# A change to a kernel

A Trainium2 kernel in Tile for eight cores. Each change is traced through the code before it is run; then its result is given, and at the end why.

## The inputs

From the reference program:

~~~python
kernel_name = 'mk_flamingo_gated_d1_seqx_r8_330a80'
~~~

The reference program's inputs, by name, type and shape, before any split over the cores:

~~~text
x: bfloat16 [8, 128, 128]
ctx_1024: bfloat16 [8, 128, 128]
g_xattn: bfloat16 [1]
g_ffn: bfloat16 [1]
L0_xattn_Wq: bfloat16 [128, 128]
L0_xattn_Wk: bfloat16 [128, 128]
L0_xattn_Wv: bfloat16 [128, 128]
L0_xattn_Wo: bfloat16 [128, 128]
L0_ffn_ln_gamma: bfloat16 [128]
L0_ffn_ln_beta: bfloat16 [128]
L0_ffn_router_w: bfloat16 [8, 128]
L0_ffn_gate_up_w: bfloat16 [8, 768, 128]
L0_ffn_down_w: bfloat16 [8, 128, 384]
L0_ffn_shared_gate_up_w: bfloat16 [256, 128]
L0_ffn_shared_down_w: bfloat16 [128, 128]
~~~

## The kernel

This version passes the check below.

~~~python
import concourse.bass as bass
import concourse.tile as tile
from concourse import mybir
from concourse.libnrt import (
    PhysicalAddress,
    get_dma_mask_from_physical,
    logical_to_physical_core_id,
)
F32 = mybir.dt.float32
F32R = mybir.dt.float32r
BF16 = mybir.dt.bfloat16
U32 = mybir.dt.uint32
ACT = mybir.ActivationFunctionType
ALU = mybir.AluOpType
AX = mybir.AxisListType
B = 8
S = 128
D = 128
E = 8
EPS = 1e-5
NEG = -1e9
SCALE = 8 ** -0.5
def input_shard_spec():
    return {
        "x": (("core_a", "core_b", "hbm"), None, None),
        "ctx_1024": (("core_a", "core_b", "hbm"), None, None),
    }
def kernel(tc: tile.TileContext, ins: dict, outs: list) -> None:
    nc = tc.nc
    out = outs[0]
    s, g, sp = nc.scalar, nc.gpsimd, nc.sync
    with tc.sbuf_pool(name="cst", bufs=1) as cst, tc.psum_pool(name="ps", bufs=1) as ps:
        open_ = {}
        def close(i):
            open_.pop(i)[0].__exit__(None, None, None)
        def swap(i, name):
            if i in open_:
                close(i)
            cm = tc.psum_pool(name=name, bufs=1, side=("left", "right")[i])
            open_[i] = (cm, cm.__enter__())
        def bank(tag, shape, dt, name):
            pool = open_[int(tag[1]) // 2][1] if tag[0] == "A" else ps
            return pool.tile(shape, dt, name=name, tag=tag)
        def sb(shape, dt, name):
            return cst.tile(shape, dt, name=name)
        GROUPS = ((1, 2, 3, 4), (5, 6, 7))
        recv = [sb([32 * len(rs), 512], BF16, f"recv{i}") for i, rs in enumerate(GROUPS)]
        mine = sb([128, 128], BF16, "mine")
        with tc.manual_schedule():
            _compute(tc, ins, nc, bank, swap, sb, mine)
        close(0)
        close(1)
        arrived = [tc.alloc_semaphore(f"arrived{i}") for i in range(2)]
        gathered = [tc.alloc_semaphore(f"gathered{i}") for i in range(2)]
        sent = tc.alloc_semaphore("sent")
        with tc.tile_critical(done={(gathered[0], 1): [recv[0]], (gathered[1], 1): [recv[1], mine]}):
            for arm in g.switch_core_id(n=128):
                rank = arm.logical % 8
                root = PhysicalAddress.from_phys(
                    logical_to_physical_core_id(arm.logical - rank, arm.node_id_4), arm.pa.node_id)
                total = [0, 0]
                for i, rs in enumerate(GROUPS):
                    for k, r in enumerate(rs):
                        src = PhysicalAddress.from_phys(
                            logical_to_physical_core_id(arm.logical - rank + r, arm.node_id_4), arm.pa.node_id)
                        m = get_dma_mask_from_physical(src.phys, root.phys)
                        total[i] += 4 * m.bit_count()
                        if r == rank:
                            for a in range(4):
                                g.remote_dma(
                                    recv[i][32 * k:32 * k + 32, 128 * a:128 * a + 128], mine[32 * a:32 * a + 32, :],
                                    remote_sem=arrived[i], local_sem=sent,
                                    pid=root.pnc, routing_id=root.rid, dma_engine_mask=m)
                            for t, sem in zip(recv, gathered):
                                g.memset(t[:].bitcast(F32), 0.0).then_inc(sem, 1)
                            g.wait_ge(sent, 4 * m.bit_count())
                if rank == 0:
                    for i in range(2):
                        g.wait_ge(arrived[i], total[i])
                        g.nop().then_inc(gathered[i], 1)
        s.dma_start(out=out[0].rearrange("(p a) d -> a p d", a=4), in_=mine[:])
        for i, rs in enumerate(GROUPS):
            sp.dma_start(out=out[rs[0]:rs[-1] + 1].rearrange("r (p a) d -> (r p) (a d)", a=4), in_=recv[i][:])
def _compute(tc, ins, nc, bank, swap, sb, mine):
    v, s, g, pe, sp = nc.vector, nc.scalar, nc.gpsimd, nc.tensor, nc.sync
    x_sb = sb([128, 128], BF16, "x_sb")
    ctx_sb = sb([128, 128], BF16, "ctx_sb")
    wq = sb([128, 128], BF16, "wq")
    wk_ = sb([128, 128], BF16, "wk_")
    wv = sb([128, 128], BF16, "wv")
    wo = sb([128, 128], BF16, "wo")
    rw = sb([8, 128], BF16, "rw")
    vecs = sb([128, 4], BF16, "vecs")
    gb = sb([128, 128], BF16, "gb")
    brow = sb([1, 128], BF16, "brow")
    sp.dma_start(out=x_sb[:], in_=ins["x"][0])
    s.dma_start(out=ctx_sb[:], in_=ins["ctx_1024"][0])
    s.preload_act_table_set("natural_log_exp_and_others")
    s.dma_start(out=rw[:], in_=ins["L0_ffn_router_w"][:, :])
    sp.dma_start(out=wk_[:], in_=ins["L0_xattn_Wk"][:, :])
    sp.dma_start(out=wv[:], in_=ins["L0_xattn_Wv"][:, :])
    with nc.allow_non_contiguous_dma(reason="per-partition vectors"):
        sp.dma_start(out=vecs[:, 0:1], in_=ins["L0_ffn_ln_gamma"][:].unsqueeze(1))
    dif = sb([128, 128], F32, "dif")
    g.iota(dif[:], pattern=[[1, 128]], base=0, channel_multiplier=-1, allow_small_or_imprecise_dtypes=True)
    vxp = sb([128, 2, 8, 160], BF16, "vxp")
    g.memset(vxp[:].bitcast(F32)[:, :, 0:4, :], 0.0)
    g.dma_start(out=wq[:], in_=ins["L0_xattn_Wq"][:, :])
    with nc.allow_non_contiguous_dma(reason="per-partition vectors"):
        g.dma_start(out=vecs[:, 2:3], in_=ins["g_xattn"][:].partition_broadcast(128))
        g.dma_start(out=vecs[:, 3:4], in_=ins["g_ffn"][:].partition_broadcast(128))
        g.dma_start(out=wo[:], in_=ins["L0_xattn_Wo"][:, :])
        g.dma_start(out=vecs[:, 1:2], in_=ins["L0_ffn_ln_beta"][:].unsqueeze(1))
    guT = sb([128, 1, 6144], BF16, "guT")
    sguT = sb([128, 1, 256], BF16, "sguT")
    dnT = sb([128, 3, 1024], BF16, "dnT")
    sdnT = sb([128, 1, 128], BF16, "sdnT")
    gu = ins["L0_ffn_gate_up_w"][:, :, :].rearrange("e f d -> (e f) d")
    dn = ins["L0_ffn_down_w"][:, :, :].rearrange("e d f -> (e d) f")
    for kind, i in (("h", 0), ("g", 0), ("d", 0), ("g", 2), ("g", 3), ("d", 1), ("s", 0)):
        if kind == "g":
            n = 2 if i == 0 else 1
            sp.dma_start_transpose(
                out=guT[:, :, 1536 * i:1536 * (i + n)], in_=gu[1536 * i:1536 * (i + n), :])
        elif kind == "d":
            sp.dma_start_transpose(out=dnT[:, :, 512 * i:512 * i + 512], in_=dn[512 * i:512 * i + 512, :])
        elif kind == "h":
            sp.dma_start_transpose(out=sguT[:], in_=ins["L0_ffn_shared_gate_up_w"][:, :])
        else:
            sp.dma_start_transpose(out=sdnT[:], in_=ins["L0_ffn_shared_down_w"][:, :])
    st = sb([128, 9], F32, "st")
    ident = sb([128, 128], BF16, "ident")
    neg_ident = sb([128, 128], BF16, "neg_ident")
    perm = sb([128, 128], BF16, "perm")
    perm_c = sb([128, 128], BF16, "perm_c")
    mask_qk = sb([128, 128], BF16, "mask_qk")
    mask_kq = sb([128, 3, 64], BF16, "mask_kq")
    sel = sb([128, 4], F32, "sel")
    vf = sb([128, 6, 4, 8], F32, "vf")
    ones_e = sb([128, 3, 4, 32], BF16, "ones_e")
    ones_r = sb([1, 128], BF16, "ones_r")
    oner = sb([1, 128], F32, "oner")
    epsr = sb([1, 1], F32, "epsr")
    xw = sb([128, 400], F32R, "xw")
    v.memset(st[:, 6:8], 0.0)
    v.memset(st[:, 8:9], 128.0 * EPS)
    v.memset(ones_r[:], 1.0)
    v.memset(oner[:], 1.0)
    v.memset(epsr[:], (128.0 * EPS * EPS / (1.0 + EPS)) ** 0.5)
    dif_c = dif[:].rearrange("k (h p a) -> k h a p", h=2, a=4)
    v.tensor_scalar(
        out=perm_c[:].rearrange("k (h a p) -> k h a p", h=2, a=4), in0=dif_c, scalar1=0.0, scalar2=None,
        op0=ALU.is_equal)
    v.tensor_scalar(out=mask_qk[:], in0=dif[:], scalar1=0.0, scalar2=NEG, op0=ALU.is_gt, op1=ALU.mult)
    v.tensor_scalar(out=ident[:], in0=dif[:], scalar1=0.0, scalar2=None, op0=ALU.is_equal)
    for r, b0, b1, h in ((slice(0, 128), 1, 3, 1), (slice(0, 64), 0, 1, 0), (slice(64, 128), 0, 1, 1)):
        v.tensor_scalar(
            out=mask_kq[r, b0:b1].rearrange("k b (a p) -> k b a p", a=4),
            in0=dif_c[r, h].unsqueeze(1).to_broadcast([r.stop - r.start, b1 - b0, 4, 16]),
            scalar1=0.0, scalar2=NEG, op0=ALU.is_lt, op1=ALU.mult)
    v.tensor_scalar(out=neg_ident[:], in0=ident[:], scalar1=-1.0, scalar2=None, op0=ALU.mult)
    v.tensor_scalar(out=xw[:, 0:128], in0=ident[:], scalar1=-1.0 / 128, scalar2=None, op0=ALU.add)
    v.tensor_reduce(
        out=sel[:].unsqueeze(2), in_=ident[:].rearrange("p (g j c) -> p j g c", g=4, j=4),
        axis=AX.XY, op=ALU.max)
    v.memset(ones_e[:], 0.0)
    for b in range(4):
        for i, r in enumerate((slice(0, 128), slice(0, 64), slice(64, 128))):
            v.memset(ones_e[r, i, b, 8 * b:8 * b + 8], 1.0)
    swap(0, "psa0")
    swap(1, "psa1")
    sps = [bank(f"A{2 * i}", [128, 2, 512], F32, f"sps{i}") for i in range(2)]
    def se(gi, n=1):
        t = sps[gi // 2][:, :, 0:128].rearrange("p g (j k) -> p g j k", j=2)
        return t if n == 2 else t[:, gi % 2]
    def sl(gi):
        return sps[gi // 2][:, gi % 2, 128:384].rearrange("p (j k) -> p j k", j=2)
    for gi in range(4):
        for hf in (0, 64):
            pe.matmul(
                se(gi)[hf:hf + 64], lhsT=perm_c[:, 0:64], rhs=mask_qk[:, 0:64].unsqueeze(1).to_broadcast([128, 2, 64]),
                start=True, stop=False, tile_position=(0, hf))
        for hf in (0, 64):
            pe.matmul(
                sl(gi)[hf:hf + 64], lhsT=perm_c[:, 64:128],
                rhs=mask_qk[:].unsqueeze(1).to_broadcast([128, 2, 128]), start=False, stop=False,
                tile_position=(0, hf))
    tl = {}
    TL_BANK = {0: "B2", 1: "B0", 2: "B1", 3: "B3"}
    def st_mask(gi):
        tl[gi] = bank(TL_BANK[gi], [128, 2, 3, 64], F32, f"tl{gi}")
        b = 1 if gi == 3 else 0
        pe.matmul(
            tl[gi][:, :, b:3], lhsT=ident[:], rhs=mask_kq[:, b:3].unsqueeze(1).to_broadcast([128, 2, 3 - b, 64]),
            start=True, stop=False)
    def keep_warm(t, n):
        for _ in range(n):
            pe.matmul(t[:, 0, :], lhsT=ident[:], rhs=mask_qk[:], start=True, stop=True)
    pk = bank("B3", [128, 4, 128], F32, "pk")
    keep_warm(pk, 4)
    pc = bank("B0", [128, 128], BF16, "pc")
    pw = bank("B2", [128, 128], BF16, "pw")
    pwq = bank("B1", [128, 128], BF16, "pwq")
    mv = sb([128, 2], F32, "mv")
    rstd = sb([128, 1], F32, "rstd")
    xn = sb([128, 128], BF16, "xn")
    cT = sb([128, 192], BF16, "cT")
    wkT = sb([128, 128], BF16, "wkT")
    wqT = sb([128, 128], BF16, "wqT")
    wvT = sb([128, 128], BF16, "wvT")
    wo_p = sb([128, 128], F32R, "wo_p")
    ow = sb([128, 392], F32R, "ow")
    rwT = sb([128, 8], F32R, "rwT")
    rwTg = sb([128, 8], F32R, "rwTg")
    betb = sb([128, 128], F32R, "betb")
    xnT = sb([128, 128], BF16, "xnT")
    kx = sb([128, 4, 128], BF16, "kx")
    qT = sb([128, 128], BF16, "qT")
    tg = sb([128, 2], F32, "tg")
    v.bn_stats(out=st[:, 0:6], in_=x_sb[:])
    v.bn_aggr(out=mv[:], in_=st[:])
    v.memset(vxp[:, 0, 4:8, :], 0.0)
    v.tensor_scalar(
        out=perm[:].rearrange("k (a p) -> k a p", a=4), in0=dif[:].rearrange("k (p a) -> k a p", a=4),
        scalar1=0.0, scalar2=None, op0=ALU.is_equal)
    s.activation(out=rstd[:], in_=mv[:, 1:2], func=ACT.Ln)
    s.activation(out=rstd[:], in_=rstd[:], func=ACT.Exp, scale=-0.5)
    pe.transpose(pc[:], ctx_sb[:], ident[:])
    v.tensor_copy(out=cT[:, 0:128], in_=pc[:])
    v.tensor_scalar(out=xn[:], in0=x_sb[:], scalar1=mv[:, 0:1], scalar2=rstd[:], op0=ALU.subtract, op1=ALU.mult)
    v.memset(vxp[:, 1, 4:8, :], 0.0)
    g.tensor_copy(out=cT[:, 128:192], in_=cT[:, 0:64])
    with nc.allow_non_contiguous_dma(reason="per-partition vectors"):
        g.dma_start(out=gb[:], in_=ins["L0_ffn_ln_gamma"][:].partition_broadcast(128))
        g.dma_start(out=brow[:], in_=ins["L0_ffn_ln_beta"][:].unsqueeze(0))
    io = sb([128, 8], F32, "io")
    g.iota(io[:], pattern=[[1, 8]], base=0, channel_multiplier=0, allow_small_or_imprecise_dtypes=True)
    g.tensor_copy(out=xw[:, 136:264], in_=ident[:])
    g.remote_dma_hostgen_rebase()
    keep_warm(pk, 1)
    pe.transpose(pw[:], wk_[:], ident[:])
    s.copy(out=wkT[:], in_=pw[:])
    pe.transpose(pwq[:], wq[:], ident[:])
    s.copy(out=wqT[:], in_=pwq[:])
    keep_warm(pk, 2)
    pxn = bank("B0", [128, 128], F32, "pxn")
    pe.matmul(pxn[:], lhsT=xn[:], rhs=perm_c[:], start=True, stop=True)
    pe.matmul(pk[:, 0, :], lhsT=wkT[:], rhs=cT[:, 0:128], start=True, stop=True)
    s.copy(out=xnT[:], in_=pxn[:])
    prw = bank("B2", [128, 8], F32, "prw")
    pe.matmul(prw[:], lhsT=rw[:], rhs=ident[0:8, 0:8], start=True, stop=True)
    s.copy(out=rwT[:], in_=prw[:])
    v.tensor_tensor(
        out=kx[:],
        in0=pk[:, 0, :].unsqueeze(1).to_broadcast([128, 4, 128]),
        in1=sel[:].unsqueeze(2).to_broadcast([128, 4, 128]),
        op=ALU.mult,
    )
    s.activation(out=tg[:], in_=vecs[:, 2:4], func=ACT.Exp, scale=2.0)
    pwv = bank("B1", [128, 128], BF16, "pwv")
    pe.transpose(pwv[:], wv[:], ident[:])
    s.copy(out=wvT[:], in_=pwv[:])
    pq = bank("B0", [128, 128], F32, "pq")
    pe.matmul(pq[:], lhsT=wqT[:], rhs=xnT[:], start=True, stop=True)
    s.copy(out=qT[:], in_=pq[:])
    st_mask(0)
    kxe = sb([128, 2, 2, 64], BF16, "kxe")
    v.tensor_scalar(out=tg[:], in0=tg[:], scalar1=1.0, scalar2=None, op0=ALU.add)
    v.tensor_copy(out=kxe[:], in_=kx[:, :, 0:64].rearrange("p (i j) k -> p j i k", i=2))
    v.reciprocal(out=tg[:], in_=tg[:])
    v.tensor_scalar(out=tg[:], in0=tg[:], scalar1=-2.0, scalar2=1.0, op0=ALU.mult, op1=ALU.add)
    wvj = wvT[:].rearrange("d (g j c) -> d j g c", g=4, j=4)
    pv_ = bank("B1", [128, 6, 4, 8], F32, "pv_")
    pe.matmul(pv_[:, 0:4], lhsT=cT[:, 0:128], rhs=wvj, start=True, stop=True)
    pe.matmul(pv_[:, 4:6], lhsT=cT[:, 64:192], rhs=wvj[:, 2:4], start=True, stop=True)
    s.copy(out=vf[:], in_=pv_[:])
    s.activation(
        out=wo_p[:].rearrange("p (j g c) -> p j g c", g=4, j=4),
        in_=wo[:].rearrange("p (g j c) -> p j g c", g=4, j=4), func=ACT.Copy, scale=tg[:, 0:1])
    vs = vxp[:].rearrange("p i j (g c) -> p i j g c", c=40)[:, :, :, :, 0:8]
    lo_, up_ = slice(0, 64), slice(64, 128)
    g.tensor_tensor(out=rwTg[:], in0=rwT[:], in1=vecs[:, 0:1].to_broadcast([128, 8]), op=ALU.mult)
    g.tensor_copy(out=betb[:], in_=vecs[:, 1:2].to_broadcast([128, 128]))
    g.tensor_copy(out=vs[:, 0, 0:4], in_=vf[:, 0:4])
    g.tensor_copy(out=vs[lo_, 0, 4:6], in_=vf[lo_, 0:2])
    g.tensor_copy(out=vs[up_, 0, 6:8], in_=vf[up_, 4:6])
    g.tensor_tensor(out=vs[:, 1, 0:4], in0=vf[:, 0:4], in1=vs[:, 0, 0:4], op=ALU.subtract)
    g.tensor_copy(out=vs[lo_, 1, 4:6], in_=vs[lo_, 1, 0:2])
    g.tensor_tensor(out=vs[up_, 1, 6:8], in0=vf[up_, 4:6], in1=vs[up_, 0, 6:8], op=ALU.subtract)
    me = sb([128, 4, 2], BF16, "me")
    ml = sb([128, 4, 2], BF16, "ml")
    pt = sb([128, 4, 2, 3, 64], BF16, "pt")
    def rows(gi):
        return slice(32 * gi, 32 * gi + 32)
    for gi in range(4):
        for i in range(2):
            pe.matmul(
                se(gi)[64 * i:64 * i + 64], lhsT=qT[rows(gi), 0:64], rhs=kx[rows(gi), 2 * i:2 * i + 2, 0:64],
                start=False, stop=False, tile_position=(32 * gi, 64 * i))
    for gi in range(4):
        for i in range(2):
            pe.matmul(
                sl(gi)[64 * i:64 * i + 64], lhsT=qT[rows(gi), 64:128], rhs=kx[rows(gi), 2 * i:2 * i + 2, :],
                start=False, stop=True, tile_position=(32 * gi, 64 * i))
    for gi in (3, 1, 2):
        st_mask(gi)
    def t_early(gi, jj, t):
        pe.matmul(
            t, lhsT=kxe[rows(gi), jj].rearrange("p i k -> p (i k)"), rhs=qT[rows(gi), 0:64],
            start=False, stop=False, tile_position=(32 * gi, 0))
    for jj in range(2):
        for gi in range(3):
            t_early(gi, jj, tl[gi][:, jj, 0])
    for jj in range(2):
        for i in range(2):
            for gi in range(4):
                pe.matmul(
                    tl[gi][:, jj, 1 + i], lhsT=kx[rows(gi), 2 * i + jj, :], rhs=qT[rows(gi), 64:128],
                    start=False, stop=False, tile_position=(32 * gi, 0))
    def max_early(a):
        v.tensor_reduce(out=me[:, a:a + 2], in_=se(a, 2), axis=AX.X, op=ALU.max)
    def max_late(gi):
        v.tensor_reduce(out=ml[:, gi], in_=sl(gi), axis=AX.X, op=ALU.max)
    def sub_early(gi, te=None):
        for jj in range(2):
            for hf in (0, 64):
                pe.matmul(
                    (tl[gi][hf:hf + 64, jj, 0] if te is None else te[hf:hf + 64, jj]),
                    lhsT=me[:, gi, jj:jj + 1].to_broadcast([128, 64]),
                    rhs=neg_ident[:, hf:hf + 64], start=False, stop=te is not None and jj == 1, tile_position=(0, hf))
    def sub_late(gi):
        w = 64 if gi == 0 else 128
        for jj in range(2):
            for hf in range(0, 128, w):
                pe.matmul(
                    tl[gi][hf:hf + w, jj, 1:3].rearrange("p h q -> p (h q)"),
                    lhsT=ml[:, gi, jj:jj + 1].to_broadcast([128, w]), rhs=neg_ident[:],
                    start=False, stop=jj == 1, tile_position=(0, hf) if w == 64 else None)
    def exps(gi):
        b = 1 if gi == 3 else 0
        s.activation(out=pt[:, gi, :, b:3], in_=tl[gi][:, :, b:3], func=ACT.Exp, scale=SCALE)
    pv_n = {}
    def pv(gi, part, late):
        t = (num if part else den)[late]
        key = (part > 0, late)
        pv_n[key] = pv_n.get(key, 0) + 1
        for j in range(4):
            o = slice(32 * j, 32 * j + 32)
            if part:
                w = vxp[:, part - 1, j + 4 * (not late), 32 * gi:32 * gi + 32]
            else:
                w = ones_e[:, 0 if late else 1 + j // 2, gi, :]
            pe.matmul(
                t[o, :], lhsT=w, rhs=pt[:, gi, j % 2, 1 + j // 2 if late else 0],
                start=pv_n[key] == 1, stop=pv_n[key] == (8 if part else 4), tile_position=(0, 32 * j))
    htg = sb([128, 2], F32, "htg")
    max_early(0)
    max_late(0)
    max_late(1)
    max_early(2)
    max_late(2)
    max_late(3)
    sub_early(0)
    sub_early(1)
    sub_late(0)
    exps(0)
    g.tensor_scalar(out=htg[:], in0=tg[:, 1:2].to_broadcast([128, 2]), scalar1=0.5, scalar2=None, op0=ALU.mult)
    sub_late(1)
    exps(1)
    swap(0, "psb0")
    te = bank("A0", [128, 2, 64], F32, "te")
    pe.matmul(
        te[:], lhsT=ident[:], rhs=mask_kq[:, 0].unsqueeze(1).to_broadcast([128, 2, 64]), start=True, stop=False)
    for jj in range(2):
        t_early(3, jj, te[:, jj])
    sub_early(2)
    sub_early(3, te)
    s.activation(out=pt[:, 3, :, 0], in_=te[:], func=ACT.Exp, scale=SCALE)
    sub_late(2)
    exps(2)
    pwc = bank("B2", [128, 16], F32, "pwc")
    pe.matmul(pwc[:, 0:8], lhsT=xw[:, 0:128], rhs=rwTg[:], start=True, stop=True)
    pe.matmul(pwc[:, 8:16], lhsT=betb[:], rhs=rwT[:], start=True, stop=True)
    sub_late(3)
    exps(3)
    v.tensor_copy(
        out=xw[:, 128:400].rearrange("p (a b) -> p a b", a=2)[:, :, 0:8], in_=pwc[:].rearrange("p (a b) -> p a b", a=2))
    pwo = bank("A1", [128, 392], F32, "pwo")
    pe.matmul(pwo[:, 264:392], lhsT=x_sb[:], rhs=perm[:], start=True, stop=True)
    pe.matmul(pwo[:, 0:128], lhsT=wo_p[:], rhs=xw[:, 0:128], start=True, stop=True)
    v.tensor_copy(out=ow[:, 0:128], in_=pwo[:, 0:128])
    v.tensor_copy(out=ow[:, 264:392], in_=pwo[:, 264:392])
    swap(1, "psb1")
    den = [bank("B0", [128, 64], F32, "den0"), bank("A0", [128, 64], F32, "den1")]
    num = [bank("B2", [128, 64], F32, "num0"), bank("A2", [128, 64], F32, "num1")]
    acc = bank("A3", [128, 128], F32, "acc")
    for gi in (0, 1, 3):
        for part in range(3):
            pv(gi, part, 0)
    pv(2, 0, 0)
    for gi in range(4):
        pv(gi, 0, 1)
    for part in (1, 2):
        pv(2, part, 0)
    for gi in range(4):
        for part in (1, 2):
            pv(gi, part, 1)
    warm = bank("B0", [128, 4, 128], F32, "warm")
    x1v = bank("B3", [128, 129], F32, "x1v")
    x1 = bank("B1", [128, 136], F32, "x1")
    pe.matmul(pwo[:, 128:264], lhsT=wo_p[:], rhs=xw[:, 128:264], start=True, stop=True)
    pe.matmul(x1v[:, 128:129], lhsT=oner[:], rhs=epsr[:], start=True, stop=False)
    pe.matmul(x1v[:, 0:128], lhsT=ow[:, 264:392], rhs=xw[:, 0:128], start=False, stop=False)
    oT = sb([128, 128], F32R, "oT")
    oTb = sb([128, 128], BF16, "oTb")
    owb = sb([128, 128], BF16, "owb")
    g.tensor_copy(out=owb[:], in_=ow[:, 0:128])
    def norm(t, h):
        v.tensor_tensor(
            out=t[:].rearrange("d (a h p) -> d h a p", h=2, a=4)[:, h],
            in0=num[h][:].rearrange("d (a p) -> d a p", a=4), in1=rden[:, h].rearrange("d (a p) -> d a p", a=4),
            op=ALU.mult)
    lden = sb([128, 2, 64], F32, "lden")
    rden = sb([128, 2, 64], F32, "rden")
    for h in range(2):
        s.activation(out=lden[:, h], in_=den[h][:], func=ACT.Ln)
    for h in range(2):
        s.activation(out=rden[:, h], in_=lden[:, h], func=ACT.Exp, scale=-1.0)
    s.copy(out=ow[:, 128:264], in_=pwo[:, 128:264])
    for t in (oTb, oT):
        for h in range(2):
            norm(t, h)
    sq = sb([128, 129], F32, "sq")
    var = sb([128, 1], F32, "var")
    rs = sb([128, 1], F32, "rs")
    xg = sb([128, 128], BF16, "xg")
    drs = sb([128, 128], BF16, "drs")
    lg = sb([128, 8], F32, "lg")
    mx = sb([128, 8], F32, "mx")
    nT = sb([128, 128], BF16, "nT")
    pn = bank("A2", [128, 128], F32, "pn")
    pe.matmul(x1v[:, 0:128], lhsT=oTb[:], rhs=owb[:], start=False, stop=True)
    pe.matmul(x1[:], lhsT=ow[:, 264:392], rhs=xw[:, 0:136], start=True, stop=False)
    keep_warm(warm, 4)
    s.activation(out=sq[:], in_=x1v[:], func=ACT.Square, accum_out=var[:])
    pe.matmul(x1[:], lhsT=oT[:], rhs=ow[:, 0:136], start=False, stop=True)
    v.tensor_tensor(out=xg[:], in0=x1[:, 0:128], in1=gb[:], op=ALU.mult)
    pe.matmul(acc[:], lhsT=perm[:], rhs=x_sb[:], start=True, stop=False)
    pe.matmul(acc[:], lhsT=oT[:], rhs=ow[:, 136:264], start=False, stop=False)
    pe.matmul(pn[:], lhsT=brow[:], rhs=ones_r[:], start=True, stop=False)
    s.activation(out=rs[:], in_=var[:], func=ACT.Ln, scale=(1.0 + EPS) / 128)
    s.activation(out=rs[:], in_=rs[:], func=ACT.Exp, scale=-0.5)
    s.preload_act_table_set("silu_and_others")
    keep_warm(warm, 4)
    v.tensor_scalar(out=drs[:], in0=ident[:], scalar1=rs[:], scalar2=None, op0=ALU.mult)
    pe.matmul(pn[:], lhsT=xg[:], rhs=drs[:], start=False, stop=True)
    v.scalar_tensor_tensor(
        out=lg[:], in0=x1[:, 128:136], scalar=rs[:], in1=xw[:, 264:272], op0=ALU.mult, op1=ALU.add)
    v.max(out=mx[:], in_=lg[:])
    v.tensor_copy(out=nT[:], in_=pn[:])
    order = [(e, b) for e in range(6) for b in range(3)] + [(6, b) for b in range(3)] + [(8, 0)] + [(7, b) for b in range(3)]
    steps, at = [], 0
    for n in (2, 4, 4, 4, 4, 4, 3):
        steps.append(order[at:at + n])
        at += n
    last = {e: max(i for i, st_ in enumerate(steps) for x in st_ if x[0] == e) for e in range(9)}
    ypa = bank("A1", [128, 4, 128], F32, "ypa")
    gps, ups, hs, sgs, ybf = {}, {}, {}, {}, {}
    dc = sb([128, 6, 128], BF16, "dc")
    comb = sb([128, 8], F32, "comb")
    comw = sb([128, 1], BF16, "comw")
    cbb = sb([128, 128], BF16, "cbb")
    nTw = sb([128, 128], BF16, "nTw")
    nTs = sb([128, 128], BF16, "nTs")
    def proj(i, half):
        if i >= len(steps):
            return
        n = len(steps[i])
        tag = ("B2", "B1", "A0")[i % 3] if half == 0 else ("B3", "B0", "A2", "B3", "B0", "B1", "B3")[i]
        t = bank(tag, [128, n, 128], F32, f"gu{half}_{i}")
        for k, (e, b) in enumerate(steps[i]):
            if e == 8:
                w = sguT[:, 0, 128 * half:128 * half + 128]
            else:
                c0 = e * 768 + half * 384 + b * 128
                w = guT[:, 0, c0:c0 + 128]
            rhs = {7: nTw, 8: nTs}.get(e, nT)[:] if half else nT[:]
            pe.matmul(t[:, k, :], lhsT=w, rhs=rhs, start=True, stop=True)
        (ups if half else gps)[i] = t
    def silu(i):
        if i >= len(steps):
            return
        sgs[i] = sb([128, len(steps[i]), 128], F32, f"sg{i}")
        s.activation(out=sgs[i][:], in_=gps[i][:], func=ACT.Silu)
    def hmul(i):
        hs[i] = sb([128, len(steps[i]), 128], BF16, f"h{i}")
        v.tensor_tensor(out=hs[i][:], in0=ups[i][:], in1=sgs[i][:], op=ALU.mult)
    yps = {0: ypa}
    SLOT = {0: (0, 0), 1: (0, 1), 2: (1, 0), 3: (1, 1), 4: (0, 2), 5: (0, 3), 6: (2, 0)}
    def yslot(e):
        b, k = SLOT[e]
        return yps[b][:, k, :]
    def down(i, stop=False):
        n = len(steps[i])
        for k, (e, b) in enumerate(steps[i]):
            if e >= 7:
                w = sdnT[:, 0, :] if e == 8 else dnT[:, b, e * 128:e * 128 + 128]
                pe.matmul(acc[:], lhsT=hs[i][:, k, :], rhs=w, start=False, stop=stop and k == n - 1)
            else:
                pe.matmul(
                    yslot(e), lhsT=hs[i][:, k, :], rhs=dnT[:, b, e * 128:e * 128 + 128], start=b == 0, stop=b == 2)
    def yevac(e, n=2):
        b, k = SLOT[e]
        t = sb([128, n, 128], BF16, f"y{e}")
        s.copy(out=t[:], in_=yps[b][:, k:k + n, :])
        for i in range(n):
            ybf[e + i] = t[:, i, :]
    def accum(e):
        pe.matmul(acc[:], lhsT=dc[:, e, :], rhs=ybf[e], start=False, stop=False)
    proj(0, 0)
    proj(1, 0)
    proj(0, 1)
    proj(1, 1)
    ix = sb([128, 8], U32, "ix")
    nb = sb([128, 1], F32, "nb")
    th = sb([128, 8], F32, "th")
    dn_ = sb([128, 8], F32, "dn_")
    ex = sb([128, 8], F32, "ex")
    zs = sb([128, 1], F32, "zs")
    cc = sb([128, 1], F32, "cc")
    u = sb([128, 1], F32, "u")
    ixf = sb([128, 2], F32, "ixf")
    ca = sb([128, 8], F32, "ca")
    cb = sb([128, 8], F32, "cb")
    ms = sb([128, 8], F32, "ms")
    md = sb([128, 8], F32, "md")
    v.tensor_scalar(out=nb[:], in0=mx[:, 0:1], scalar1=-0.5, scalar2=None, op0=ALU.mult)
    v.max_index(out=ix[:], in_max=mx[:], in_values=lg[:])
    s.activation(out=th[:], in_=mx[:], func=ACT.Tanh, scale=0.5, bias=nb[:])
    silu(0)
    v.tensor_scalar(out=dn_[:], in0=th[:], scalar1=-1.0, scalar2=1.0, op0=ALU.mult, op1=ALU.add)
    v.reciprocal(out=dn_[:], in_=dn_[:])
    proj(2, 0)
    silu(1)
    g.tensor_copy(out=ixf[:], in_=ix[:, 0:2])
    g.tensor_scalar(out=ca[:], in0=io[:], scalar1=ixf[:, 0:1], scalar2=htg[:, 0:1], op0=ALU.is_equal, op1=ALU.mult)
    g.tensor_scalar(out=cb[:], in0=io[:], scalar1=ixf[:, 1:2], scalar2=htg[:, 0:1], op0=ALU.is_equal, op1=ALU.mult)
    g.tensor_tensor(out=ms[:], in0=ca[:], in1=cb[:], op=ALU.add)
    g.tensor_tensor(out=md[:], in0=ca[:], in1=cb[:], op=ALU.subtract)
    hmul(0)
    v.scalar_tensor_tensor(out=ex[:], in0=th[:], scalar=1.0, in1=dn_[:], op0=ALU.add, op1=ALU.mult, accum_out=zs[:])
    g.tensor_scalar(out=cc[:], in0=ex[:, 1:2], scalar1=-0.5, scalar2=0.5, op0=ALU.mult, op1=ALU.add)
    g.tensor_tensor(out=nTs[:], in0=nT[:], in1=tg[:, 1:2].to_broadcast([128, 128]), op=ALU.mult)
    v.reciprocal(out=zs[:], in_=zs[:])
    proj(3, 0)
    proj(2, 1)
    silu(2)
    hmul(1)
    s.activation(out=u[:], in_=cc[:], func=ACT.Tanh, scale=zs[:])
    v.scalar_tensor_tensor(out=comb[:], in0=md[:], scalar=u[:], in1=ms[:], op0=ALU.mult, op1=ALU.add)
    proj(3, 1)
    down(0)
    proj(4, 0)
    silu(3)
    hmul(2)
    g.tensor_copy(out=comw[:], in_=comb[:, 7:8])
    def diag(e):
        g.tensor_tensor(
            out=dc[:, e:e + 2, :], in0=ident[:].unsqueeze(1).to_broadcast([128, 2, 128]),
            in1=comb[:, e:e + 2].unsqueeze(2).to_broadcast([128, 2, 128]), op=ALU.mult)
    diag(0)
    proj(5, 0)
    proj(4, 1)
    pcb = bank("B2", [128, 128], F32, "pcb")
    pe.matmul(pcb[:], lhsT=comw[:].to_broadcast([128, 128]), rhs=ident[:], start=True, stop=True)
    down(1)
    silu(4)
    s.copy(out=cbb[:], in_=pcb[:])
    g.tensor_tensor(out=nTw[:], in0=nT[:], in1=cbb[:], op=ALU.mult)
    diag(2)
    diag(4)
    hmul(3)
    silu(5)
    yevac(0)
    yps[1] = bank("A2", [128, 4, 128], F32, "ypb")
    down(2)
    proj(5, 1)
    proj(6, 0)
    proj(6, 1)
    hmul(4)
    down(3)
    silu(6)
    hmul(5)
    yevac(2)
    yps[2] = bank("A0", [128, 1, 128], F32, "yp6")
    down(4)
    accum(0)
    accum(1)
    hmul(6)
    yevac(4)
    down(5)
    accum(2)
    accum(3)
    y6 = sb([128, 128], F32, "y6")
    v.tensor_scalar(out=y6[:], in0=yslot(6), scalar1=comb[:, 6:7], scalar2=None, op0=ALU.mult)
    accum(4)
    accum(5)
    down(6, stop=True)
    v.tensor_tensor(out=mine[:], in0=y6[:], in1=acc[:], op=ALU.add)
~~~

## The check

Each version is built for the chip and then run in the instruction-level simulator with its race detector on. The run must end, and the outputs must be finite and agree with the reference within bounds. A version can fail by a data race, a semaphore race, a deadlock, NaN or inf, wrong values, a read of memory that it has not written, or a refusal by the build. The simulator fills memory that was never written with NaN and refuses most reads of bytes that still belong to an earlier tile. Tile gives a tile its slot at its first write; tiles of one tag take their slots in the order in which the code first writes them, while other ready work may be reordered; a deadlock over slots is found when the kernel is built.

## Change 1, to the kernel above

~~~diff
--- before.py
+++ after.py
@@ -164,27 +164,23 @@
         out=sel[:].unsqueeze(2), in_=ident[:].rearrange("p (g j c) -> p j g c", g=4, j=4),
         axis=AX.XY, op=ALU.max)
     v.memset(ones_e[:], 0.0)
-    for b in range(4):
-        for i, r in enumerate((slice(0, 128), slice(0, 64), slice(64, 128))):
-            v.memset(ones_e[r, i, b, 8 * b:8 * b + 8], 1.0)
     swap(0, "psa0")
     swap(1, "psa1")
-    sps = [bank(f"A{2 * i}", [128, 2, 512], F32, f"sps{i}") for i in range(2)]
+    spe = bank("A2", [128, 8, 64], F32, "spe")
+    spl = [bank("A0", [128, 4, 128], F32, "spl0"), bank("A3", [128, 4, 128], F32, "spl1")]
     def se(gi, n=1):
-        t = sps[gi // 2][:, :, 0:128].rearrange("p g (j k) -> p g j k", j=2)
-        return t if n == 2 else t[:, gi % 2]
+        return spe[:, 2 * gi:2 * gi + 2 * n]
     def sl(gi):
-        return sps[gi // 2][:, gi % 2, 128:384].rearrange("p (j k) -> p j k", j=2)
-    for gi in range(4):
+        return spl[gi // 2][:, 2 * (gi % 2):2 * (gi % 2) + 2]
+    for hf in (0, 64):
+        pe.matmul(
+            spe[hf:hf + 64], lhsT=perm_c[:, 0:64], rhs=mask_qk[:, 0:64].unsqueeze(1).to_broadcast([128, 8, 64]),
+            start=True, stop=False, tile_position=(0, hf))
+    for i in range(2):
         for hf in (0, 64):
             pe.matmul(
-                se(gi)[hf:hf + 64], lhsT=perm_c[:, 0:64], rhs=mask_qk[:, 0:64].unsqueeze(1).to_broadcast([128, 2, 64]),
+                spl[i][hf:hf + 64], lhsT=perm_c[:, 64:128], rhs=mask_qk[:].unsqueeze(1).to_broadcast([128, 4, 128]),
                 start=True, stop=False, tile_position=(0, hf))
-        for hf in (0, 64):
-            pe.matmul(
-                sl(gi)[hf:hf + 64], lhsT=perm_c[:, 64:128],
-                rhs=mask_qk[:].unsqueeze(1).to_broadcast([128, 2, 128]), start=False, stop=False,
-                tile_position=(0, hf))
     tl = {}
     TL_BANK = {0: "B2", 1: "B0", 2: "B1", 3: "B3"}
     def st_mask(gi):
@@ -229,6 +225,9 @@
     v.tensor_copy(out=cT[:, 0:128], in_=pc[:])
     v.tensor_scalar(out=xn[:], in0=x_sb[:], scalar1=mv[:, 0:1], scalar2=rstd[:], op0=ALU.subtract, op1=ALU.mult)
     v.memset(vxp[:, 1, 4:8, :], 0.0)
+    for b in range(4):
+        for i, r in enumerate((slice(0, 128), slice(0, 64), slice(64, 128))):
+            v.memset(ones_e[r, i, b, 8 * b:8 * b + 8], 1.0)
     g.tensor_copy(out=cT[:, 128:192], in_=cT[:, 0:64])
     with nc.allow_non_contiguous_dma(reason="per-partition vectors"):
         g.dma_start(out=gb[:], in_=ins["L0_ffn_ln_gamma"][:].partition_broadcast(128))
@@ -296,12 +295,12 @@
         for i in range(2):
             pe.matmul(
                 se(gi)[64 * i:64 * i + 64], lhsT=qT[rows(gi), 0:64], rhs=kx[rows(gi), 2 * i:2 * i + 2, 0:64],
-                start=False, stop=False, tile_position=(32 * gi, 64 * i))
+                start=False, stop=gi == 3, tile_position=(32 * gi, 64 * i))
     for gi in range(4):
         for i in range(2):
             pe.matmul(
                 sl(gi)[64 * i:64 * i + 64], lhsT=qT[rows(gi), 64:128], rhs=kx[rows(gi), 2 * i:2 * i + 2, :],
-                start=False, stop=True, tile_position=(32 * gi, 64 * i))
+                start=False, stop=gi % 2 == 1, tile_position=(32 * gi, 64 * i))
     for gi in (3, 1, 2):
         st_mask(gi)
     def t_early(gi, jj, t):
~~~

### Trace

1. The diff, hunk by hunk.
 - The twelve `ones_e` memsets leave the setup section.
 - `sps` (two two-bank tiles, tags A0 and A2) becomes `spe` [128,8,64] on A2, `spl[0]` [128,4,128] on A0 and `spl[1]` on A3.
 - `se` and `sl` become slices of these.
 - The mask matmuls drop from sixteen to six, all with `start=True`.
 - The `ones_e` memsets return after `v.memset(vxp[:, 1, 4:8, :], 0.0)`.
 - The early score matmuls stop at `gi == 3`, and the late ones at `gi % 2 == 1`.

2. Pools and space. `bank` picks the pool by `int(tag[1]) // 2`, so A0 goes to psa0 (left) and A2 and A3 go to psa1 (right). `spe` holds 8*64 = 512 fp32, 2048 bytes, one bank. Each `spl` holds 4*128 = 512 fp32, also one bank. The total is B0 to B3 plus 1 plus 2, or 7 of 8 banks. After `swap(0, "psb0")`, A0 and A1 need two banks on the left beside the two of psa1 on the right, which makes 8. It fits.

3. Does `swap(0, "psb0")` retire anything still needed? psa0 now holds only `spl[0]`, the late scores of gi 0 and 1. Its readers `max_late(0)` and `max_late(1)` are written before the swap. `spe` and `spl[1]` live in psa1 until `swap(1, "psb1")`, after `max_early(2)` and `max_late(3)`. The lifetimes hold.

4. Mask matmuls. For hf=0, `spe[0:64]` takes lhsT `perm_c[:, 0:64]` (K=128, M=64) and a broadcast rhs of 8*64 = 512 columns, within one bank. For hf=64 it covers partitions 64..127. By the Trainium skill's PSUM page, `first_mm` clears the bank only on the quadrants written, so the second half leaves the first half's bits alone. Every element of `spe` is written with its bit set before the scores add. `spl[i]` has 4*128 = 512 columns and works the same way. No byte of the three tiles stays unwritten.

5. Indices. `se(gi)` is `spe[:, 2gi:2gi+2]`: gi=0 gives 0:2, gi=1 gives 2:4, gi=3 gives 6:8. `sl(0)` is `spl[0][:, 0:2]`, `sl(1)` is `spl[0][:, 2:4]`, and `sl(3)` is `spl[1][:, 2:4]`. The score output [64,2,64] matches rhs `kx[rows, 2i:2i+2, 0:64]`. The arithmetic result is the same as before.

6. Reduction shape. `max_early(0)` now reads `spe[:, 0:4]`, which is [128,4,64], and writes `me[:, 0:2]`, which is [128,2,2]. Both sides carry four results per partition in order j-within-g, so the values land correctly. Whether the builder demands equal dimension lists is not in the printed code. The `sel` reduce already writes [128,4,1] for a two-axis reduce while `max_late` writes [128,2] for one axis, so some looseness in rank is accepted. A refusal remains possible but is not shown.

7. The `ones_e` move. The zero memset stays earlier on the Vector queue, and the ones follow after the `xn` work. The first reader is `pv(...)` with part 0, far below, and Tile tracks that write. Nothing reads `ones_e` in between.

8. Score matmuls and row tiles. The early loop issues gi=0 i=0 at `tile_position=(0, 0)`, then (0,64), then gi=1 i=0 at (32,0), (32,64), then (64,0), and last (96,64). Each has K=32, so the four gi values use four disjoint row groups of the array. Which banks do they write?
 - Before the change, `sps[gi // 2][:, gi % 2]` gave each gi a stride of 512 fp32, so each had a whole bank of its own.
 - Now all four write `spe`, one bank.
 - gi=0 i=0 and gi=1 i=0 both write partitions 0..63 of that bank, at columns 0:128 and 128:256.

9. Is anything placed between those two writes? They are on one engine, with disjoint columns and no reader between them. Tile gives two TensorE instructions queue order only. The Trainium skill's TensorE page says matmuls in differing row groups run concurrently, starting about 4 ns apart, although they finish in program order. Issue order therefore does not separate their writes. The i=1 matmul of gi=0 lies between them but uses another column group, and it does not hold back row group 32.

10. What does that overlap mean? The Trainium skill's PSUM page says different row tiles cannot access the same PSUM bank at the same time, that software must synchronise them, and that two such writes into one bank × quadrant raise a collision. The 128 columns per matmul are well above the 4 columns at which the error was measured. Disjoint columns do not help, since the conflict is per bank × quadrant.

11. The late loop has the same pattern. gi=0 at (0,0) and gi=1 at (32,0) both write `spl[0]` partitions 0..63, at columns 0:256 and 256:512. gi=2 and gi=3 share `spl[1]` at row groups 64 and 96. No semaphore separates these either.

12. Do other matmuls of the kernel mix row tiles in one bank? The `tl[gi]` tiles sit on B2, B0, B1 and B3, one per gi. `te` takes only row tile 96 beside full-height K=128 matmuls, which overlap its rows and so cannot run beside it. The `tl[gi]` tiles and `te` keep row tiles in separate banks; the new layout of `spe` and `spl` breaks this.

13. Stop flags. The last early write per half has `stop=True`, and the last late write per `spl` half does too. The maxima follow all of them, so no read comes before its stop.

14. Weighing. Slots, values, lifetimes and first writes close. The unordered writes from different row tiles into `spe`, and again into `spl`, are met on every schedule in which the array overlaps them, starting with gi=0 against gi=1 of the early loop. The dimension mismatch of step 6 would be met earlier, at build, but is only a possibility. The forecast is a PSUM bank conflict reported as a race, with a remaining chance that the check does not model row-tile overlap and the version passes.

Verdict before the run: it fails with a data race (chance of passing: 27 in 100).

### Result

The version failed with a data race.

~~~text
concourse.bass_interp.WorkerRaceCondition: Worker process crashed during simulation: 1 (exit code 1), 2 (exit code 1), 3 (exit code 1), 4 (exit code 1), 5 (exit code 1), 6 (exit code 1), 7 (exit code 1), 8 (exit code 1)
Worker 1 raised bass_rust.PsumBankConflict: PSUM bank conflict (core 0): PE WRITE(spe_177) and the earlier PE WRITE(spe_177) both use PSUM bank 6, partitions 0-31, and nothing orders them: the earlier instruction is PE instruction #50 and engine PE is only synchronized with PE instructions through #42. PSUM collision: two Tensor Engine matmuls from different row tiles (stationary operands at SBUF partitions 0 and 32, tiling mode 32x64) write the same PSUM bank quadrant (partitions 0-63 and 0-63) without ordering. The PE array runs different row tiles of one tiling mode concurrently; on trn2 th [cut]
Prior Instruction I-284 :  PE Matmult wait:S[DVE_88]>=35 out=[dt.float32@spe_177_set:[[512, 64], [1, 128]]] in=[dt.bfloat16@kx_207_set:[[512, 32], [128, 2], [1, 64]], dt.bfloat16@qT_208_set:[[128, 32], [1, 64]]] start_tensor_calc=False stop_tensor_calc=False tile_size=(32, 64) tile_position=(0, 0) ldweights=False  layer=timed_kernel
Current Instruction I-286 :  PE Matmult out=[dt.float32@spe_177_set+128:[[512, 64], [1, 128]]] in=[dt.bfloat16@kx_207_set+16384:[[512, 32], [128, 2], [1, 64]], dt.bfloat16@qT_208_set+4096:[[128, 32], [1, 64]]] start_tensor_calc=False stop_tensor_calc=False tile_size=(32, 64) tile_position=(32, 0) ldweights=False  layer=timed_kernel
Prior Instruction Traceback:
File "kernel.py", line 50, in kernel
_compute(tc, ins, nc, bank, swap, sb, mine)
File "kernel.py", line 296, in _compute
pe.matmul(
~~~

## Why change 1 failed

Another version passed the same check. Against the failing version:

~~~diff
--- before.py
+++ after.py
@@ -166,21 +166,24 @@
     v.memset(ones_e[:], 0.0)
     swap(0, "psa0")
     swap(1, "psa1")
-    spe = bank("A2", [128, 8, 64], F32, "spe")
-    spl = [bank("A0", [128, 4, 128], F32, "spl0"), bank("A3", [128, 4, 128], F32, "spl1")]
+    sps = [bank(f"A{2 * i}", [128, 1024], F32, f"sps{i}") for i in range(2)]
     def se(gi, n=1):
-        return spe[:, 2 * gi:2 * gi + 2 * n]
+        c = 384 + 128 * (gi % 2)
+        t = sps[gi // 2][:, c:c + 128 * n].rearrange("p (g j k) -> p g j k", g=n, j=2)
+        return t if n == 2 else t[:, 0]
     def sl(gi):
-        return spl[gi // 2][:, 2 * (gi % 2):2 * (gi % 2) + 2]
-    for hf in (0, 64):
-        pe.matmul(
-            spe[hf:hf + 64], lhsT=perm_c[:, 0:64], rhs=mask_qk[:, 0:64].unsqueeze(1).to_broadcast([128, 8, 64]),
-            start=True, stop=False, tile_position=(0, hf))
-    for i in range(2):
+        c = 128 + 512 * (gi % 2)
+        return sps[gi // 2][:, c:c + 256].rearrange("p (j k) -> p j k", j=2)
+    for gi in range(4):
         for hf in (0, 64):
             pe.matmul(
-                spl[i][hf:hf + 64], lhsT=perm_c[:, 64:128], rhs=mask_qk[:].unsqueeze(1).to_broadcast([128, 4, 128]),
+                se(gi)[hf:hf + 64], lhsT=perm_c[:, 0:64], rhs=mask_qk[:, 0:64].unsqueeze(1).to_broadcast([128, 2, 64]),
                 start=True, stop=False, tile_position=(0, hf))
+        for hf in (0, 64):
+            pe.matmul(
+                sl(gi)[hf:hf + 64], lhsT=perm_c[:, 64:128],
+                rhs=mask_qk[:].unsqueeze(1).to_broadcast([128, 2, 128]), start=False, stop=False,
+                tile_position=(0, hf))
     tl = {}
     TL_BANK = {0: "B2", 1: "B0", 2: "B1", 3: "B3"}
     def st_mask(gi):
@@ -295,12 +298,12 @@
         for i in range(2):
             pe.matmul(
                 se(gi)[64 * i:64 * i + 64], lhsT=qT[rows(gi), 0:64], rhs=kx[rows(gi), 2 * i:2 * i + 2, 0:64],
-                start=False, stop=gi == 3, tile_position=(32 * gi, 64 * i))
+                start=False, stop=False, tile_position=(32 * gi, 64 * i))
     for gi in range(4):
         for i in range(2):
             pe.matmul(
                 sl(gi)[64 * i:64 * i + 64], lhsT=qT[rows(gi), 64:128], rhs=kx[rows(gi), 2 * i:2 * i + 2, :],
-                start=False, stop=gi % 2 == 1, tile_position=(32 * gi, 64 * i))
+                start=False, stop=True, tile_position=(32 * gi, 64 * i))
     for gi in (3, 1, 2):
         st_mask(gi)
     def t_early(gi, jj, t):
~~~

The change packs the early scores of all four `gi` into one bank: `se` returns `spe[:, 2 * gi:2 * gi + 2 * n]`, and `spe` is 8*64 fp32, 2048 bytes. The early loop writes it with `tile_position=(32 * gi, 64 * i)`, so each `gi` is a different row tile.

Matmul I-284, at (0, 0), writes columns 0 to 127 on partitions 0 to 63. I-286, at (32, 0), writes the same partitions from column 128. Nothing orders the two: the message says PE is synchronized with itself only through #42, while the earlier write is #50.

The deciding rule is printed in the message and on the PSUM page: different row tiles may not access one bank at the same time, and software must keep them apart. Disjoint columns do not help. `spl`, with two `gi` to a bank, has the same fault; the run stopped before showing it (not run).

The repair's hunk 1 makes `sps` two banks wide, with starts at 384 and 512 for `se` and 128 and 640 for `sl`. Each `gi` then stays inside its own 512-column bank, as in the passing kernel. That removes the shared bank, so it is a cure for these pairs.

The fault is not only the simulator's: the PSUM page records error 1004 on the chip for such pairs at four or more columns per matmul, and these write 128.

The trace in hindsight. The forecast was right. Steps 8 to 10 decided it, and step 8 named the reported buffer and the pair gi=0 and gi=1. Step 14 leaves "a remaining chance that the check does not model row-tile overlap"; the message closes that doubt. The build went through, so step 6's doubt about a refusal over the [128,4,64] reduce is settled too; that step rested on a guess about the builder. Step 11's late-loop pairs in `spl` follow from the code but were not run.

To carry over. When PSUM tiles are repacked, list for each bank the `tile_position` rows of every matmul writing it; two different row tiles of one tiling mode in one bank and quadrant need an ordering, even at disjoint columns.
